# A change to a kernel

A Trainium2 kernel in raw Bass. Each change is traced through the code before it is run; then its result is given, and at the end why.

## The inputs

From the reference program:

~~~python
kernel_name = 'mk_adj_ffn_d1_adj_512_6ccd2b'
~~~

The reference program's inputs, by name, type and shape:

~~~text
x: float32 [3327, 512]
adj: float32 [3327, 3327]
L0_gnn_w: float32 [512, 512]
L0_ffn_gw1: float32 [512, 256]
L0_ffn_gb1: float32 [256]
L0_ffn_gw2: float32 [256, 8]
L0_ffn_gb2: float32 [8]
L0_ffn_we1: float32 [8, 512, 1024]
L0_ffn_be1: float32 [8, 1024]
L0_ffn_we2: float32 [8, 1024, 512]
L0_ffn_be2: float32 [8, 512]
~~~

## The kernel

This version passes the check below. Parts that the changes do not touch are left out, as marked.

~~~python
import concourse.bass as bass
from concourse import mybir
from contextlib import ExitStack
F32 = mybir.dt.float32
F32R = mybir.dt.float32r
BF16 = mybir.dt.bfloat16
I32 = mybir.dt.int32
U32 = mybir.dt.uint32
ALU = mybir.AluOpType
ACT = mybir.ActivationFunctionType
AX = mybir.AxisListType
P = 128
N_TOK = 3327
NT = -(-N_TOK // P)
NP = NT * P
D = 512
DC = D // P
GH = 256
GC = GH // P
E = 8
H = 1024
HC = H // P
TOP_K = 2
EPS = 1e-5
S_ROWS = 256
SJ = S_ROWS // P
CAP = -(-NP // S_ROWS) * S_ROWS
STEPS = (TOP_K * NP + E * (S_ROWS - 1)) // S_ROWS
DUMMY = NP
ROWS = NP + S_ROWS
SLOTS = (E + 1) * CAP
CW = 512
CT = CW // P
NCH = -(-NP // CW)
RING = 4
def build(nc, x, adj, adj_t, w, gw1, gb1, gw2, gb2, we1, be1, we2, be2, out):
    ctx = ExitStack()
    with ctx:
        arena = [-(-nc.sbuf_base // 32) * 32]
        def at(name, shape, dt):
            n = 1
            for k in shape[1:]:
                n *= k
            size = -(-n * (2 if dt == BF16 else 4) // 32) * 32
            t = nc.alloc_sbuf_tensor_at(name, shape, dt, offset=arena[0])
            arena[0] += size
            return t
        def sem(name):
            return ctx.enter_context(nc.semaphore(name))
        ident = at("ident", [P, P], F32)
# ... lines 51 to 106 left out
        pay = at("pay", [P, 2, 2, TOP_K, 2], I32)
# ... lines 108 to 117 left out
        HALF = NP // 2
# ... lines 119 to 123 left out
        def over(name, shape, dt, place):
            return nc.alloc_sbuf_tensor_at(name, shape, dt, offset=place)
# ... lines 126 to 137 left out
        PRE = SLOTS // P
# ... lines 139 to 157 left out
        bank = [ctx.enter_context(nc.psum_tensor(f"bank{b}", [P, 512], F32)) for b in range(8)]
        BY, BG, BS = 4, 6, 7
        L_AT, R_AT, C_AT = 0, 32, 64
        m_dram = nc.dram_tensor("m_dram", (P, CT, D), F32).ap()
        xln = nc.dram_tensor("xln", (ROWS, D), F32).ap()
        lists = nc.dram_tensor("lists", (SLOTS, 2), I32).ap()
# ... lines 164 to 180 left out
        bank_full = sem("bank_full")
        bank_read = sem("bank_read")
        late_st = sem("late_st")
        late_ld = sem("late_ld")
        m_full = sem("m_full")
        w_hi_done = sem("w_hi_done")
        w_lo_done = sem("w_lo_done")
        mt_ready = sem("mt_ready")
        mt_hi_done = sem("mt_hi_done")
        mt_lo_done = sem("mt_lo_done")
        y_ready = sem("y_ready")
        neg_done = sem("neg_done")
        exp_done = sem("exp_done")
        x1_done = sem("x1_done")
        mv2_done = sem("mv2_done")
        rstd2_done = sem("rstd2_done")
# ... lines 197 to 200 left out
        xt_hi_done = sem("xt_hi_done")
        xt_lo_done = sem("xt_lo_done")
        g_ready = sem("g_ready")
        g_done = sem("g_done")
        l_ready = sem("l_ready")
        lc_done = sem("lc_done")
        le_done = sem("le_done")
        pd_done = sem("pd_done")
        pe2_done = sem("pe2_done")
        mask_done = sem("mask_done")
        r_ready = sem("r_ready")
        route_done = sem("route_done")
        list_st = sem("list_st")
        sched_done = sem("sched_done")
        dve_own = sem("dve_own")
        pool_own = sem("pool_own")
        phase1 = sem("phase1")
        lg_ld = sem("lg_ld")
        ly_ld = sem("ly_ld")
        w1_ld = [sem(f"w1_ld{i}") for i in range(4)]
        w2_ld = [sem(f"w2_ld{i}") for i in range(4)]
        be1_ld = sem("be1_ld")
        be2_ld = sem("be2_ld")
        xg_ld = sem("xg_ld")
        xe_ready = sem("xe_ready")
# ... lines 226 to 241 left out
        LATE = 3
        M_AT = {0: 0, 1: 1, 2: 2, LATE: 1, 4: 0, 5: 2, 6: 0}
        turns = [((2, 3), 0, 3), ((0, 1), 0, 6), ((2, 3), 3, 9), ((0, 1), 6, 12), ((2, 3), 9, 15),
                 ((0, 1), 12, 18), ((2, 3), 15, 21), ((0, 1), 18, NT), ((2, 3), 21, NT)]
        units = []
        for cs, j0, j1 in turns:
            units += [(0, j, c, j == j0, j == j1 - 1) for j in range(j0, j1) for c in cs]
        for g in range(1, NCH - 3):
            units += [(g, j, g + 3, j == 0, j == NT - 1) for j in range(NT)]
        NU = len(units)
        N_PAIR = NT // 2
        FIRST = next(u for u, v in enumerate(units) if v[0] == 1)
        def chunk_tiles(c):
            return min(CT, NT - c * CT)
        def bank_no(g, c, i):
            return (c % 2 * CT if g == 0 else 0) + i
        full = [(u, v[2], i) for u, v in enumerate(units) if v[4] for i in range(chunk_tiles(v[2]))]
        number = {(u, i): n + 1 for n, (u, c, i) in enumerate(full)}
        def before_bank(u, b):
            ns = [n + 1 for n, (v, c, i) in enumerate(full) if v < u and bank_no(units[v][0], c, i) == b]
            return ns[-1] if ns else 0
        last_turn = {c: u for u, c, i in full}
        first_turn = {}
        for u, c, i in full:
            first_turn.setdefault(c, u)
        need = {}
        for u, v in enumerate(units):
            need.setdefault(v[1], u)
        row_at = {}
        for j in range(NT):
            row_at.setdefault(max(0, min(4 * (j - 2), need[j] - 2)), []).append(j)
        pair_at, spread = {}, {}
        for p in range(N_PAIR):
            ready = last_turn[2 * p // CT] + 2
            before = pair_at[p - 1] + 5 * spread[p - 1] if p else 0
            pair_at[p] = max(ready, before, FIRST + 1)
            spread[p] = 2 if units[min(pair_at[p], NU - 1)][2] == NCH - 1 else 1
        pair_at[N_PAIR - 1] = NU + 3
        STAGE = {"mt": 0, "y0": 1, "elu0": 2, "y1": 3, "xt0": 4, "elu1": 4, "norm1": 5, "xt1": 6, "gate": 7,
                 "logit": 8, "rank": 9}
        def stage_at(p, name):
            return pair_at[p] + STAGE[name] * spread[p]
        REACT = RING
        def events(stages, shift):
            found = {}
            for p in range(N_PAIR):
                for name, fn in stages:
                    found.setdefault(stage_at(p, name) + shift, []).append((fn, p))
            return found
        def run(found, u):
            for fn, p in found.pop(u, ()):
                fn(p)
        def finish(found):
            for u in sorted(found):
                run(found, u)
        def dinv(t):
            return rs[:, t, 1:2]
        def wait_unit(eng, u):
            if units[u][4]:
                eng.wait_ge(bank_full, number[u, chunk_tiles(units[u][2]) - 1])
            else:
                eng.wait_ge(unit_done, sum(1 for v in units[:u + 1] if not v[4]))
        def m_tile(t):
            return m_raw[:, M_AT[t // CT], t % CT, :]
        block = ctx.enter_context(nc.Block())
        @block.sync
        def _(sp):
            def load_rows(j):
                if j >= 2:
                    sp.wait_ge(xn_done, j - 1)
                sp.dma_start(x_in[:, j % 2, :], x[j * P:(j + 1) * P, :]).then_inc(x_ld[j % 2], 16)
                for h in range(2):
                    n = 2 * j + h
                    if n >= 3:
                        sp.wait_ge(deg_done, n - 2)
                    sp.dma_start(row_in[:, n % 3, :], adj[j * P:(j + 1) * P, h * HALF:(h + 1) * HALF])\
                      .then_inc(row_ld[n % 3], 16)
            def load_weights():
                sp.wait_ge(deg_done, 2 * NT)
                sp.dma_start(w_raw[:, :, :], w.rearrange("(c p) n -> p c n", p=P)).then_inc(w_ld, 16)
                sp.dma_start(gw1_raw[:, :, :], gw1.rearrange("(c p) n -> p c n", p=P)).then_inc(w_ld, 16)
            def load_pair_x(p):
                for q in range(2):
                    if p == 0:
                        sp.wait_ge(xn_done, NT - 1 + q)
                    else:
                        sp.wait_ge(x1_st[q], 16 * p)
                        sp.wait_ge(xl_done, 2 * p - 1 + q)
                    t = 2 * p + q
                    sp.dma_start(x_in[:, q, :], x[t * P:(t + 1) * P, :]).then_inc(x_ld[q], 16)
            def load_late():
                sp.wait_ge(late_st, 16)
                sp.wait_ge(x1_done, 2 * CT)
                sp.dma_start(m_raw[:, M_AT[LATE], :, :], m_dram).then_inc(late_ld, 16)
            post = events([("y0", load_pair_x)], 4)
            post.setdefault(stage_at(3, "rank") + 1, []).append((lambda p: load_late(), None))
            post.setdefault(need[NT - 1] + 8, []).append((lambda p: load_weights(), None))
            for u, (g, j, c, first, last) in enumerate(units):
                run(post, u)
                if u == 0:
                    load_rows(0)
                for jj in row_at.get(u, ()):
                    if jj + 1 < NT:
                        load_rows(jj + 1)
                if u >= RING:
                    sp.wait_ge(a_lo_done, u - RING + 1)
                n = chunk_tiles(c) * P
                sp.dma_start(a_raw[:, u % RING, 0:n],
                             adj_t[j * P:(j + 1) * P, c * CW:c * CW + n]).then_inc(a_ld[u % RING], 16)
                if u == 3:
                    sp.dma_start(gw2_sb[:, :, :], gw2.rearrange("(c p) n -> p c n", p=P)).then_inc(const_ld, 16)
                    sp.dma_start(gb1_sb[:, :], gb1).then_inc(const_ld, 16)
                    sp.dma_start(gb2_sb[:, :], gb2.partition_broadcast(P)).then_inc(const_ld, 16)
            finish(post)
            sp.wait_ge(phase1, 2)
            def step_loads(s, first):
# ... lines 358 to 383 left out
        def _(pool):
            own = [0]
            def link(ins):
                own[0] += 1
                ins.then_inc(pool_own, 1)
                pool.wait_ge(pool_own, own[0])
            pool.memset(ident[:, :], 0.0).then_inc(pool_own, 1)
            pool.memset(ones[:, :], 1.0).then_inc(pool_own, 1)
            pool.memset(ones_bf[:, :], 1.0).then_inc(pool_own, 1)
# ... lines 393 to 415 left out
            def norm_scale(j):
                k = j % 2
                pool.wait_ge(mv_done, j + 1)
                pool.wait_ge(deg_done, 2 * j + 2)
                link(pool.tensor_tensor(pk[:, k, 0:1], mv[:, j, 1:2], ln_add[:, 0:1], ALU.add))
                link(pool.tensor_tensor(deg1[:, k, :], deg[:, j, 0:1], deg[:, j, 1:2], ALU.add))
                link(pool.tensor_tensor(pk[:, k, 1:2], deg1[:, k, :], ln_add[:, 1:2], ALU.add))
                link(pool.tensor_tensor(rs[:, j, :], pk[:, k, :], ln_pow[:, :], ALU.pow))
                pool.tensor_tensor(scl[:, j:j + 1], rs[:, j, 0:1], rs[:, j, 1:2], ALU.mult).then_inc(scl_done, 1)
            def add_self(c):
                for i in range(chunk_tiles(c)):
                    t = c * CT + i
                    m = m_late[:, i, :] if c == LATE else m_tile(t)
                    pool.wait_ge(bank_read, number[last_turn[c], i])
                    if first_turn[c] != last_turn[c]:
                        link(pool.tensor_tensor(m, m, xs_hi[:, t, :].bitcast(F32), ALU.add))
                    pool.tensor_tensor(m, m, xs_lo[:, t, :].bitcast(F32), ALU.add).then_inc(m_full, 1)
                if c == LATE:
                    pool.wait_ge(m_full, (LATE + 1) * CT)
                    pool.dma_start(m_dram, m_late[:, :, :]).then_inc(late_st, 16)
            def norm2(p, q):
                for t in (2 * p + q,):
                    pool.wait_ge(mv2_done, t + 1)
                    link(pool.tensor_tensor(pk2[:, q, :], mv2[:, q, 1:2], ln_add[:, 0:1], ALU.add))
                    pool.tensor_tensor(rstd2[:, q, :], pk2[:, q, :], ln_pow[:, 0:1], ALU.pow).then_inc(rstd2_done, 1)
                    pool.dma_start(out[t * P:(t + 1) * P, :], x_in[:, q, :]).then_inc(x1_st[q], 16)
            def store_rows(p, q):
                for t in (2 * p + q,):
                    pool.wait_ge(xl_done, t + 1)
                    pool.dma_start(xln[t * P:(t + 1) * P, :], x_n[:, q, :]).then_inc(xln_st[q], 16)
            def scatter_lists(p):
                pool.wait_ge(route_done, p + 1)
                if p == 0:
                    pool.wait_ge(pre_st, 48)
                for q in range(2):
                    for k in range(TOP_K):
                        pool.indirect_dma_start(
                            out=lists[:, :], out_offset=bass.IndirectOffsetOnAxis(
                                ap=slot[:, p % 2, q, k:k + 1].bitcast(U32), axis=0),
                            in_=pay[:, p % 2, q, k, :], in_offset=None).then_inc(list_st, 16)
            for j in range(NT):
                norm_scale(j)
            work = []
            for c in range(NCH):
                work.append((last_turn[c] + REACT, 0, add_self, (c,)))
            for p in range(N_PAIR):
                work.append((stage_at(p, "elu0") + REACT, 1, norm2, (p, 0)))
                work.append((stage_at(p, "y1") + REACT, 2, store_rows, (p, 0)))
                work.append((stage_at(p, "elu1") + REACT, 1, norm2, (p, 1)))
                work.append((stage_at(p, "norm1") + REACT, 2, store_rows, (p, 1)))
                work.append((stage_at(p, "rank") + REACT, 3, scatter_lists, (p,)))
            for _, _, fn, args in sorted(work, key=lambda v: v[:2]):
                fn(*args)
            pool.wait_ge(list_st, 16 * 2 * TOP_K * N_PAIR)
            for q in range(2):
                pool.wait_ge(x1_st[q], 16 * N_PAIR)
                pool.wait_ge(xln_st[q], 16 * N_PAIR)
            pool.nop().then_inc(phase1, 1)
            pool.wait_ge(phase1, 2)
            def load_for_y(s):
                row = pool.value_load(sched[0:1, s, 0:1], min_val=0, max_val=SLOTS - S_ROWS)
                ex = pool.value_load(sched[0:1, s, 1:2], min_val=0, max_val=E - 1)
                pool.dma_start(list_y[:, :, :], lists[bass.ds(row, S_ROWS), :]
                               .rearrange("(p j) c -> p j c", p=P)).then_inc(ly_ld, 16)
                pool.dma_start(be2_sb[:, :], be2[bass.ds(ex, 1), :]
                               .rearrange("o n -> (o n)").partition_broadcast(P)).then_inc(be2_ld, 16)
            def gather(s, first):
                pool.wait_ge(lg_ld, 16 * s + 16)
                if not first:
                    pool.wait_ge(xe_ready, SJ * s)
                pool.sem_inc(waited, 1)
                for jj in range(SJ):
                    pool.indirect_dma_start(
                        out=x_g[:, jj, :], out_offset=None, in_=xln[:, :],
                        in_offset=bass.IndirectOffsetOnAxis(
                            ap=list_g[:, jj, 0:1].bitcast(U32), axis=0)).then_inc(xg_ld, 16)
            def add_rows(s):
                for jj in range(SJ):
                    pool.wait_ge(yw_done, SJ * s + jj + 1)
                    pool.sem_inc(waited, 1)
                    pool.indirect_dma_start(
                        out=out[:, :], out_offset=bass.IndirectOffsetOnAxis(
                            ap=list_y[:, jj, 0:1].bitcast(U32), axis=0),
                        in_=y_sb[:, jj, :], in_offset=None, compute_op=ALU.add).then_inc(y_add, 16)
                    pool.wait_ge(y_add, 16 * (SJ * s + jj + 1))
            gather(0, True)
# ... lines 502 to 511 left out
        def _(act):
            def evac_mt(p, q):
                t = 2 * p + q
                act.wait_ge(mt_ready, t + 1)
                if t > 0:
                    act.wait_ge(y_ready, t)
                act.activation(mt_hi[:, :, :], bank[BY + q][:, :].rearrange("p (c n) -> p c n", c=DC),
                               ACT.Copy).then_inc(mt_hi_done, 1)
            def exp_neg(p, q):
                t = 2 * p + q
                act.wait_ge(neg_done, t + 1)
                act.activation(m_tile(t), m_tile(t), ACT.Exp).then_inc(exp_done, 1)
            def evac_xt(p, q):
                if p == 0 and q == 0:
                    act.wait_ge(late_st, 16)
                act.wait_ge(xt_ready, 2 * p + q + 1)
                act.activation(xt_hi[:, :, q * P:(q + 1) * P],
                               bank[BG][:, :].rearrange("p (c n) -> p c n", c=DC),
                               ACT.Copy).then_inc(xt_hi_done, 1)
            def relu_gate(p):
                act.wait_ge(g_ready, p + 1)
                act.wait_ge(const_ld, 48)
                for hb in range(GC):
                    act.activation(g_t[:, hb, :], bank[BG][:, hb * 256:(hb + 1) * 256], ACT.Relu,
                                   bias=gb1_sb[:, hb:hb + 1]).then_inc(g_done, 1)
            def exp_logits(p):
                act.wait_ge(lc_done, p + 1)
                act.activation(le[:, :, :], lc[:, :, :], ACT.Exp).then_inc(le_done, 1)
                act.wait_ge(pd_done, p + 1)
                act.activation(pe2[:, :], pd[:, :], ACT.Exp).then_inc(pe2_done, 1)
            post = events([("mt", lambda p: evac_mt(p, 0)), ("y0", lambda p: evac_mt(p, 1)),
                           ("y0", lambda p: exp_neg(p, 0)), ("y1", lambda p: exp_neg(p, 1)),
                           ("xt0", lambda p: evac_xt(p, 0)), ("xt1", lambda p: evac_xt(p, 1)),
                           ("gate", relu_gate), ("logit", exp_logits)], REACT)
            def split_weights(_):
                act.wait_ge(w_ld, 32)
                act.activation(w_hi[:, :, :], w_raw[:, :, :], ACT.Copy).then_inc(w_hi_done, 1)
                act.activation(gw1_hi[:, :, :], gw1_raw[:, :, :], ACT.Copy).then_inc(w_hi_done, 1)
            post.setdefault(FIRST - 4, []).append((split_weights, None))
            def degree(j):
                for n in (2 * j, 2 * j + 1):
                    act.wait_ge(row_ld[n % 3], 16 * (n // 3 + 1))
                    act.activation(row_in[:, n % 3, :], row_in[:, n % 3, :], ACT.Copy,
                                   accum_out=deg[:, j, n % 2:n % 2 + 1]).then_inc(deg_done, 1)
            def xs_split(j):
                act.wait_ge(xn_done, j + 1)
                act.activation(xs_hi[:, j, :], x_n[:, j % 2, :], ACT.Copy).then_inc(xs_hi_done, 1)
            degree(0)
            for u, (g, j, c, first, last) in enumerate(units):
                run(post, u)
                for jj in row_at.get(u, ()):
                    xs_split(jj)
                    if jj + 1 < NT:
                        degree(jj + 1)
                n = chunk_tiles(c) * P
                act.wait_ge(a_ld[u % RING], 16 * (u // RING + 1))
                if u >= RING:
                    wait_unit(act, u - RING)
                act.activation(a_hi[:, u % RING, 0:n], a_raw[:, u % RING, 0:n], ACT.Copy).then_inc(a_hi_done, 1)
            finish(post)
            act.wait_ge(phase1, 2)
            def w1_split(s, m, first):
                act.wait_ge(w1_ld[m], 16 * s + 16)
                if not first:
                    act.wait_ge(h_ready, HC * (s - 1) + 2 * m + 2)
                act.activation(w1_hi[:, :, m * 256:(m + 1) * 256], w1_raw[:, :, m * 256:(m + 1) * 256],
                               ACT.Copy).then_inc(w1_hi_done, 1)
            def w2_split(s, m, first):
                act.wait_ge(w2_ld[m], 16 * s + 16)
                if not first:
                    if m < 3:
                        act.wait_ge(w2_used, 3 * (s - 1) + m + 1)
                    else:
                        act.wait_ge(ye_ready, SJ * s)
                act.activation(w2_hi[:, 2 * m:2 * m + 2, :], w2_raw[:, 2 * m:2 * m + 2, :],
                               ACT.Copy).then_inc(w2_hi_done, 1)
            def xe_split(s):
                for jj in range(SJ):
                    act.wait_ge(xe_ready, SJ * s + jj + 1)
                    act.activation(xe_hi[:, :, jj * P:(jj + 1) * P],
                                   bank[jj][:, :].rearrange("p (c n) -> p c n", c=DC),
                                   ACT.Copy).then_inc(xe_hi_done, 1)
            def step(s, nxt):
# ... lines 595 to 620 left out
        def _(dve):
            own = [0]
            def link(ins):
                own[0] += 1
                ins.then_inc(dve_own, 1)
                dve.wait_ge(dve_own, own[0])
# ... lines 627 to 631 left out
            link(dve.tensor_copy(base[:, :], base0[:, :]))
            def stats(j):
                dve.wait_ge(x_ld[j % 2], 16 * (j // 2 + 1))
                link(dve.bn_stats(stat6[:, j % 2, :], x_in[:, j % 2, :]))
                dve.bn_aggr(mv[:, j, :], stat6[:, j % 2, :]).then_inc(mv_done, 1)
            def xs_make(j):
                dve.wait_ge(scl_done, j + 1)
                dve.wait_ge(mv_done, j + 1)
                if j >= 2:
                    dve.wait_ge(xs_lo_done, j - 1)
                dve.tensor_scalar(x_n[:, j % 2, :], x_in[:, j % 2, :], mv[:, j, 0:1], scl[:, j:j + 1],
                                  ALU.subtract, ALU.mult).then_inc(xn_done, 1)
            def xs_rest(j):
                dve.wait_ge(xs_hi_done, j + 1)
                dve.tensor_tensor(xs_lo[:, j, :], x_n[:, j % 2, :], xs_hi[:, j, :].bitcast(F32),
                                  ALU.subtract).then_inc(xs_lo_done, 1)
            def read_banks(u):
                g, _, c, _, _ = units[u]
                for i in range(chunk_tiles(c)):
# ... lines 651 to 656 left out
                    if first_turn[c] == last_turn[c]:
                        dve.tensor_tensor(m, src, xs_hi[:, t, :].bitcast(F32), ALU.add).then_inc(bank_read, 1)
                    elif u == first_turn[c]:
                        dve.tensor_copy(m, src).then_inc(bank_read, 1)
                    else:
                        dve.tensor_tensor(m, m, src, ALU.add).then_inc(bank_read, 1)
            def mt_rest(p, q):
                dve.wait_ge(mt_hi_done, 2 * p + q + 1)
                dve.tensor_tensor(mt_lo[:, :, :], bank[BY + q][:, :].rearrange("p (c n) -> p c n", c=DC),
                                  mt_hi[:, :, :].bitcast(F32), ALU.subtract).then_inc(mt_lo_done, 1)
            def neg_part(p, q):
                t = 2 * p + q
                dve.wait_ge(y_ready, t + 1)
                dve.tensor_scalar(m_tile(t), bank[BY + q][:, :], dinv(t), 0.0,
                                  ALU.mult, ALU.min).then_inc(neg_done, 1)
            def elu(p, q):
                t = 2 * p + q
                dve.wait_ge(exp_done, t + 1)
                link(dve.tensor_scalar(m_tile(t), m_tile(t), -1.0, None, ALU.add))
                link(dve.scalar_tensor_tensor(m_tile(t), bank[BY + q][:, :], dinv(t), m_tile(t),
                                              ALU.mult, ALU.max))
                dve.wait_ge(x_ld[q], 16 * (NT // 2 + p + 1))
                dve.tensor_tensor(x_in[:, q, :], m_tile(t), x_in[:, q, :], ALU.add).then_inc(x1_done, 1)
                dve.wait_ge(x1_done, t + 1)
                link(dve.bn_stats(stat6[:, q, :], x_in[:, q, :]))
                dve.bn_aggr(mv2[:, q, :], stat6[:, q, :]).then_inc(mv2_done, 1)
            def norm(p, q):
                t = 2 * p + q
                dve.wait_ge(rstd2_done, t + 1)
                dve.wait_ge(mv2_done, t + 1)
                if p > 0:
                    dve.wait_ge(xln_st[q], 16 * p)
                dve.tensor_scalar(x_n[:, q, :], x_in[:, q, :], mv2[:, q, 0:1], rstd2[:, q, :],
                                  ALU.subtract, ALU.mult).then_inc(xl_done, 1)
            def xt_rest(p, q):
                dve.wait_ge(xt_hi_done, 2 * p + q + 1)
                dve.tensor_tensor(xt_lo[:, :, q * P:(q + 1) * P],
                                  bank[BG][:, :].rearrange("p (c n) -> p c n", c=DC),
                                  xt_hi[:, :, q * P:(q + 1) * P].bitcast(F32),
                                  ALU.subtract).then_inc(xt_lo_done, 1)
            def experts(p):
                dve.wait_ge(l_ready, p + 1)
                dve.wait_ge(const_ld, 48)
                link(dve.tensor_tensor(lg[:, :, :], bank[BS][:, L_AT:L_AT + 2 * E].rearrange("p (q e) -> p q e", q=2),
                                       gb2_sb[:, :].unsqueeze(1).to_broadcast([P, 2, E]), ALU.add))
                link(dve.tensor_reduce(lmax[:, :], lg[:, :, :], AX.X, ALU.max))
                dve.tensor_tensor(lc[:, :, :], lg[:, :, :], lmax[:, :].unsqueeze(2).to_broadcast([P, 2, E]),
                                  ALU.subtract).then_inc(lc_done, 1)
# ... lines 705 to 709 left out
                for q in range(2):
                    link(dve.max(top[:, q, :], prob[:, q, :]))
                dve.tensor_tensor(pd[:, :], top[:, :, 1], top[:, :, 0], ALU.subtract).then_inc(pd_done, 1)
                for q in range(2):
                    link(dve.max_index(topi[:, q, :], top[:, q, :], prob[:, q, :]))
                link(dve.tensor_copy(topf[:, :, :], topi[:, :, :]))
                for q in range(2):
                    for k in range(TOP_K):
                        link(dve.tensor_scalar(hot[:, q, k, :], cols8[:, :], topf[:, q, k:k + 1], None, ALU.is_equal))
                dve.tensor_tensor(mask[:, :, :], hot[:, :, 0, :], hot[:, :, 1, :], ALU.add).then_inc(mask_done, 1)
                dve.wait_ge(pe2_done, p + 1)
                link(dve.tensor_scalar(pden[:, :], pe2[:, :], 1.0, None, ALU.add))
                link(dve.reciprocal(wts[:, :, 0], pden[:, :]))
                link(dve.tensor_tensor(wts[:, :, 1], wts[:, :, 0], pe2[:, :], ALU.mult))
            def slots(p):
                b = p % 2
                dve.wait_ge(r_ready, p + 1)
                link(dve.tensor_tensor(rb[:, :, :], bank[BS][:, R_AT:R_AT + 2 * E].rearrange("p (q e) -> p q e", q=2),
                                       base[:, :].unsqueeze(1).to_broadcast([P, 2, E]), ALU.add))
                link(dve.tensor_tensor(pick[:, :, :, :], hot[:, :, :, :],
                                       rb[:, :, :].unsqueeze(2).to_broadcast([P, 2, TOP_K, E]), ALU.mult))
                link(dve.tensor_reduce(slotf[:, :, :], pick[:, :, :, :], AX.X, ALU.add))
                if p >= 2:
                    dve.wait_ge(list_st, 16 * 2 * TOP_K * (p - 1))
                link(dve.tensor_copy(slot[:, b, :, :], slotf[:, :, :]))
                link(dve.tensor_copy(pay[:, b, :, :, 0],
                                     tok_id[:, 2 * p:2 * p + 2].unsqueeze(2).to_broadcast([P, 2, TOP_K])))
                link(dve.tensor_copy(pay[:, b, :, :, 1].bitcast(F32), wts[:, :, :]))
                dve.tensor_tensor(base[:, :], base[:, :], bank[BS][:, C_AT:C_AT + E], ALU.add).then_inc(route_done, 1)
                dve.wait_ge(route_done, p + 1)
            def rest_weights(_):
                dve.wait_ge(w_hi_done, 2)
                dve.tensor_tensor(w_lo[:, :, :], w_raw[:, :, :], w_hi[:, :, :].bitcast(F32),
                                  ALU.subtract).then_inc(w_lo_done, 1)
                dve.tensor_tensor(gw1_lo[:, :, :], gw1_raw[:, :, :], gw1_hi[:, :, :].bitcast(F32),
                                  ALU.subtract).then_inc(w_lo_done, 1)
            post = events([("mt", lambda p: mt_rest(p, 0)), ("y0", lambda p: neg_part(p, 0)),
                           ("y0", lambda p: mt_rest(p, 1)), ("elu0", lambda p: elu(p, 0)),
                           ("y1", lambda p: neg_part(p, 1)), ("y1", lambda p: norm(p, 0)),
                           ("xt0", lambda p: xt_rest(p, 0)), ("elu1", lambda p: elu(p, 1)),
                           ("norm1", lambda p: norm(p, 1)), ("xt1", lambda p: xt_rest(p, 1)),
                           ("logit", experts), ("rank", slots)], REACT)
            for u in sorted({v for v, _, _ in full}):
                end = u + 1 if units[u][0] == 0 and u + 1 in {v for v, _, _ in full} else u
                post.setdefault(end + RING - 1, []).append((read_banks, u))
            post.setdefault(FIRST - 4, []).append((rest_weights, None))
            stats(0)
            for u, (g, j, c, first, last) in enumerate(units):
                run(post, u)
                for jj in row_at.get(u, ()):
                    if jj + 1 < NT:
                        stats(jj + 1)
                    xs_make(jj)
                    xs_rest(jj)
                n = chunk_tiles(c) * P
                dve.wait_ge(a_hi_done, u + 1)
                dve.tensor_tensor(a_lo[:, u % RING, 0:n], a_raw[:, u % RING, 0:n],
                                  a_hi[:, u % RING, 0:n].bitcast(F32), ALU.subtract).then_inc(a_lo_done, 1)
            finish(post)
            link(dve.tensor_tensor(cnt[:, :], base[:, :], base0[:, :], ALU.subtract))
            link(dve.tensor_scalar(tiles_i[:, :], cnt[:, :], float(S_ROWS - 1), None, ALU.add))
            link(dve.tensor_scalar(tiles_i[:, :], tiles_i[:, :], S_ROWS.bit_length() - 1, None,
                                   ALU.logical_shift_right))
            link(dve.tensor_copy(tiles_f[:, :], tiles_i[:, :]))
# ... lines 774 to 783 left out
            link(dve.tensor_tensor(s_t[:, :], s_i[:, :], s_t[:, :], ALU.subtract))
            link(dve.tensor_scalar(s_t[:, :], s_t[:, :], float(S_ROWS), None, ALU.mult))
            link(dve.tensor_scalar(s_r[:, :, 1], s_e[:, :], float(E - 1), None, ALU.min))
            link(dve.tensor_scalar(s_r[:, :, 0], s_e[:, :], float(CAP), None, ALU.mult))
            link(dve.tensor_tensor(s_r[:, :, 0], s_r[:, :, 0], s_t[:, :], ALU.add))
            dve.tensor_copy(sched[:, :, :], s_r[:, :, :]).then_inc(phase1, 1)
            dve.wait_ge(phase1, 2)
            def w1_rest(s, m):
                dve.wait_ge(w1_hi_done, 4 * s + m + 1)
                dve.tensor_tensor(w1_lo[:, :, m * 256:(m + 1) * 256], w1_raw[:, :, m * 256:(m + 1) * 256],
                                  w1_hi[:, :, m * 256:(m + 1) * 256].bitcast(F32),
                                  ALU.subtract).then_inc(w1_lo_done, 1)
            def w2_rest(s, m):
                dve.wait_ge(w2_hi_done, 4 * s + m + 1)
                dve.tensor_tensor(w2_lo[:, 2 * m:2 * m + 2, :], w2_raw[:, 2 * m:2 * m + 2, :],
                                  w2_hi[:, 2 * m:2 * m + 2, :].bitcast(F32),
                                  ALU.subtract).then_inc(w2_lo_done, 1)
            def xe_rest(s):
                for jj in range(SJ):
                    dve.wait_ge(xe_hi_done, SJ * s + jj + 1)
                    dve.tensor_tensor(xe_lo[:, :, jj * P:(jj + 1) * P],
                                      bank[jj][:, :].rearrange("p (c n) -> p c n", c=DC),
                                      xe_hi[:, :, jj * P:(jj + 1) * P].bitcast(F32),
                                      ALU.subtract).then_inc(xe_lo_done, 1)
            def weigh(s, first):
                dve.wait_ge(be2_ld, 16 * s + 16)
                dve.wait_ge(ly_ld, 16 * s + 16)
                for jj in range(SJ):
                    dve.wait_ge(ye_ready, SJ * s + jj + 1)
                    if not first:
                        dve.wait_ge(y_add, 16 * (SJ * (s - 1) + jj + 1))
                    dve.tensor_tensor(y_sb[:, jj, :], bank[6 + jj][:, :], be2_sb[:, :], ALU.add).then_inc(yb_done, 1)
                    dve.wait_ge(yb_done, SJ * s + jj + 1)
                    dve.tensor_scalar(y_sb[:, jj, :], y_sb[:, jj, :], list_y[:, jj, 1:2].bitcast(F32), None,
                                      ALU.mult).then_inc(yw_done, 1)
            def step(s, nxt, earlier):
                for m in range(4):
                    dve.wait_ge(h_hi_done, 4 * s + m + 1)
                    dve.tensor_tensor(h_lo[:, 2 * m:2 * m + 2, :], bank[2 + m][:, :].rearrange("p (k n) -> p k n", k=2),
                                      h_hi[:, 2 * m:2 * m + 2, :].bitcast(F32), ALU.subtract).then_inc(h_lo_done, 1)
                    if m == 0 and earlier > 0:
                        weigh(s - 1, earlier == 1)
                    if nxt:
# ... lines 827 to 836 left out
            step(0, True, 0)
            step(1, True, 1)
            with dve.Fori(2, STEPS - 1) as s:
                step(s, True, 2)
            step(STEPS - 1, False, 2)
            weigh(STEPS - 1, False)
        @block.tensor
        def _(pe):
            def three(dst, a_h, a_l, b_h, b_l, start, stop):
                pe.matmul(dst, a_h, b_h, start=start, stop=False)
                pe.matmul(dst, a_h, b_l, start=False, stop=False)
                return pe.matmul(dst, a_l, b_h, start=False, stop=stop)
            def transpose_m(p):
                for q in range(2):
                    t = 2 * p + q
                    if t // CT == LATE:
                        pe.wait_ge(late_ld, 16)
                    else:
                        pe.wait_ge(m_full, t + 1)
                    if p == 0:
                        pe.wait_ge(bank_read, before_bank(NU, BY + 3))
                    else:
                        pe.wait_ge(x1_done, t - 1)
                    for d in range(DC):
                        last = pe.transpose(bank[BY + q][:, d * P:(d + 1) * P],
                                            m_tile(t)[:, d * P:(d + 1) * P], ident[:, :])
                    last.then_inc(mt_ready, 1)
            def project(p, q):
                t = 2 * p + q
                pe.wait_ge(mt_lo_done, t + 1)
                pe.wait_ge(w_lo_done, 2)
                for d in range(DC):
                    last = three(bank[BY + q][:, :], mt_hi[:, d, :], mt_lo[:, d, :],
                                 w_hi[:, d, :], w_lo[:, d, :], d == 0, d == DC - 1)
                last.then_inc(y_ready, 1)
            def transpose_x(p, q):
                t = 2 * p + q
                pe.wait_ge(xl_done, t + 1)
                pe.wait_ge(xt_lo_done, t)
                if p > 0:
                    pe.wait_ge(g_done, GC * p)
                for d in range(DC):
                    last = pe.transpose(bank[BG][:, d * P:(d + 1) * P], x_n[:, q, d * P:(d + 1) * P],
                                        ident[:, :])
                last.then_inc(xt_ready, 1)
            def gate(p):
                pe.wait_ge(xt_lo_done, 2 * p + 2)
                for hb in range(GC):
                    for d in range(DC):
                        last = three(bank[BG][:, hb * 256:(hb + 1) * 256],
                                     gw1_hi[:, d, hb * P:(hb + 1) * P], gw1_lo[:, d, hb * P:(hb + 1) * P],
                                     xt_hi[:, d, :], xt_lo[:, d, :], d == 0, d == DC - 1)
                last.then_inc(g_ready, 1)
            def logits(p):
                pe.wait_ge(g_done, GC * (p + 1))
                pe.wait_ge(const_ld, 48)
                if p > 0:
                    pe.wait_ge(route_done, p)
                for q in range(2):
                    for hb in range(GC):
                        last = pe.matmul(bank[BS][:, L_AT + q * E:L_AT + (q + 1) * E], g_t[:, hb, q * P:(q + 1) * P],
                                         gw2_sb[:, hb, :], start=hb == 0, stop=hb == GC - 1)
                last.then_inc(l_ready, 1)
            def ranks(p):
                pe.wait_ge(mask_done, p + 1)
                r = bank[BS]
                pe.matmul(r[:, R_AT:R_AT + E], upper[:, :], mask[:, 0, :], start=True, stop=True)
                pe.matmul(r[:, R_AT + E:R_AT + 2 * E], upper[:, :], mask[:, 1, :], start=True, stop=False)
                pe.matmul(r[:, R_AT + E:R_AT + 2 * E], ones_bf[:, :], mask[:, 0, :], start=False, stop=True)
                pe.matmul(r[:, C_AT:C_AT + E], ones_bf[:, :], mask[:, 0, :], start=True, stop=False)
                pe.matmul(r[:, C_AT:C_AT + E], ones_bf[:, :], mask[:, 1, :], start=False,
                          stop=True).then_inc(r_ready, 1)
            post = events([("mt", transpose_m), ("y0", lambda p: project(p, 0)), ("y1", lambda p: project(p, 1)),
                           ("xt0", lambda p: transpose_x(p, 0)), ("xt1", lambda p: transpose_x(p, 1)), ("gate", gate), ("logit", logits), ("rank", ranks)], 0)
            pe.wait_ge(consts, 1)
            for u, (g, j, c, first, closes) in enumerate(units):
                pe.wait_ge(xs_lo_done, j + 1)
                pe.wait_ge(a_lo_done, u + 1)
                k = u % RING
                for i in range(chunk_tiles(c)):
                    b = bank_no(g, c, i)
                    if first and before_bank(u, b):
                        pe.wait_ge(bank_read, before_bank(u, b))
                    last = three(bank[b][:, :], a_hi[:, k, i * P:(i + 1) * P], a_lo[:, k, i * P:(i + 1) * P],
                                 xs_hi[:, j, :], xs_lo[:, j, :], first, closes)
                    if closes:
                        last.then_inc(bank_full, 1)
                if not closes:
                    last.then_inc(unit_done, 1)
                run(post, u)
            finish(post)
            pe.wait_ge(phase1, 2)
            def transpose_xe(s, first):
                if not first:
                    pe.wait_ge(xe_lo_done, SJ * s)
                for jj in range(SJ):
                    pe.wait_ge(xg_ld, 16 * (SJ * s + SJ))
                    for d in range(DC):
                        last = pe.transpose(bank[jj][:, d * P:(d + 1) * P], x_g[:, jj, d * P:(d + 1) * P],
                                            ident[:, :])
                    last.then_inc(xe_ready, 1)
            def step(s, nxt, first):
                pe.wait_ge(xe_lo_done, SJ * s + SJ)
                for k in range(HC):
# ... lines 941 to 944 left out
                    for d in range(DC):
                        last = three(bank[2 + k // 2][:, k % 2 * 256:k % 2 * 256 + 256],
                                     w1_hi[:, d, k * P:(k + 1) * P], w1_lo[:, d, k * P:(k + 1) * P],
                                     xe_hi[:, d, :], xe_lo[:, d, :], d == 0, d == DC - 1)
                    last.then_inc(h_ready, 1)
                if nxt:
                    transpose_xe(s + 1, False)
                if not first:
                    pe.wait_ge(yw_done, SJ * s)
                for k in range(HC):
# ... lines 955 to 957 left out
                    for jj in range(SJ):
                        last = three(bank[6 + jj][:, :], h_hi[:, k, jj * P:(jj + 1) * P], h_lo[:, k, jj * P:(jj + 1) * P],
                                     w2_hi[:, k, :], w2_lo[:, k, :], k == 0, k == HC - 1)
                        if k == HC - 1:
                            last.then_inc(ye_ready, 1)
                        elif k % 2 and jj == SJ - 1:
                            last.then_inc(w2_used, 1)
            transpose_xe(0, True)
            step(0, True, True)
# ... lines 967 to 969 left out
def kernel(x, adj, L0_gnn_w, L0_ffn_gw1, L0_ffn_gb1, L0_ffn_gw2, L0_ffn_gb2, L0_ffn_we1, L0_ffn_be1,
# ... lines 971 to 994 left out
    args = [nc.dram_tensor(n, a.shape, mb.dt.from_np(a.dtype), kind="ExternalInput").ap() for n, a in arrays.items()]
    args.append(nc.dram_tensor("out_rows", (ROWS, D), F32, kind="ExternalOutput").ap())
# ... lines 997 to 1000 left out
~~~

## The check

Each version is built for the chip and then run in the instruction-level simulator with its race detector on. The run must end, and the outputs must be finite and agree with the reference within bounds. A version can fail by a data race, a semaphore race, a deadlock, NaN or inf, wrong values, a read of memory that it has not written, or a refusal by the build. The simulator fills memory that was never written with NaN and refuses most reads of bytes that still belong to an earlier tile.

## Change 1, to the kernel above

~~~diff
--- before.py
+++ after.py
@@ -210,7 +210,7 @@
         mask_done = sem("mask_done")
         r_ready = sem("r_ready")
         route_done = sem("route_done")
-        list_st = sem("list_st")
+        list_st = [sem(f"list_st{q}") for q in range(2)]
         sched_done = sem("sched_done")
         dve_own = sem("dve_own")
         pool_own = sem("pool_own")
@@ -267,9 +267,11 @@
         need = {}
         for u, v in enumerate(units):
             need.setdefault(v[1], u)
-        row_at = {}
+        row_at, xs_at = {}, {}
         for j in range(NT):
-            row_at.setdefault(max(0, min(4 * (j - 2), need[j] - 2)), []).append(j)
+            u = need[j] if j < 3 else min(4 * (j - 2) + 1, need[j])
+            xs_at.setdefault(u, []).append(j)
+            row_at.setdefault(max(0, u - 1), []).append(j)
         pair_at, spread = {}, {}
         for p in range(N_PAIR):
             ready = last_turn[2 * p // CT] + 2
@@ -277,8 +279,8 @@
             pair_at[p] = max(ready, before, FIRST + 1)
             spread[p] = 2 if units[min(pair_at[p], NU - 1)][2] == NCH - 1 else 1
         pair_at[N_PAIR - 1] = NU + 3
-        STAGE = {"mt": 0, "y0": 1, "elu0": 2, "y1": 3, "xt0": 4, "elu1": 4, "norm1": 5, "xt1": 6, "gate": 7,
-                 "logit": 8, "rank": 9}
+        STAGE = {"mt0": 0, "mt1": 1, "y0": 1, "elu0": 2, "y1": 3, "elu1": 4, "norm1": 5, "xt0": 5, "xt1": 7,
+                 "gate": 8, "logit": 9, "rank": 10}
         def stage_at(p, name):
             return pair_at[p] + STAGE[name] * spread[p]
         REACT = RING
@@ -338,11 +340,8 @@
             post.setdefault(need[NT - 1] + 8, []).append((lambda p: load_weights(), None))
             for u, (g, j, c, first, last) in enumerate(units):
                 run(post, u)
-                if u == 0:
-                    load_rows(0)
                 for jj in row_at.get(u, ()):
-                    if jj + 1 < NT:
-                        load_rows(jj + 1)
+                    load_rows(jj)
                 if u >= RING:
                     sp.wait_ge(a_lo_done, u - RING + 1)
                 n = chunk_tiles(c) * P
@@ -452,7 +451,7 @@
                         pool.indirect_dma_start(
                             out=lists[:, :], out_offset=bass.IndirectOffsetOnAxis(
                                 ap=slot[:, p % 2, q, k:k + 1].bitcast(U32), axis=0),
-                            in_=pay[:, p % 2, q, k, :], in_offset=None).then_inc(list_st, 16)
+                            in_=pay[:, p % 2, q, k, :], in_offset=None).then_inc(list_st[p % 2], 16)
             for j in range(NT):
                 norm_scale(j)
             work = []
@@ -466,8 +465,8 @@
                 work.append((stage_at(p, "rank") + REACT, 3, scatter_lists, (p,)))
             for _, _, fn, args in sorted(work, key=lambda v: v[:2]):
                 fn(*args)
-            pool.wait_ge(list_st, 16 * 2 * TOP_K * N_PAIR)
             for q in range(2):
+                pool.wait_ge(list_st[q], 16 * 2 * TOP_K * ((N_PAIR + 1 - q) // 2))
                 pool.wait_ge(x1_st[q], 16 * N_PAIR)
                 pool.wait_ge(xln_st[q], 16 * N_PAIR)
             pool.nop().then_inc(phase1, 1)
@@ -539,7 +538,7 @@
                 act.activation(le[:, :, :], lc[:, :, :], ACT.Exp).then_inc(le_done, 1)
                 act.wait_ge(pd_done, p + 1)
                 act.activation(pe2[:, :], pd[:, :], ACT.Exp).then_inc(pe2_done, 1)
-            post = events([("mt", lambda p: evac_mt(p, 0)), ("y0", lambda p: evac_mt(p, 1)),
+            post = events([("mt0", lambda p: evac_mt(p, 0)), ("mt1", lambda p: evac_mt(p, 1)),
                            ("y0", lambda p: exp_neg(p, 0)), ("y1", lambda p: exp_neg(p, 1)),
                            ("xt0", lambda p: evac_xt(p, 0)), ("xt1", lambda p: evac_xt(p, 1)),
                            ("gate", relu_gate), ("logit", exp_logits)], REACT)
@@ -556,13 +555,12 @@
             def xs_split(j):
                 act.wait_ge(xn_done, j + 1)
                 act.activation(xs_hi[:, j, :], x_n[:, j % 2, :], ACT.Copy).then_inc(xs_hi_done, 1)
-            degree(0)
             for u, (g, j, c, first, last) in enumerate(units):
                 run(post, u)
                 for jj in row_at.get(u, ()):
+                    degree(jj)
+                for jj in xs_at.get(u, ()):
                     xs_split(jj)
-                    if jj + 1 < NT:
-                        degree(jj + 1)
                 n = chunk_tiles(c) * P
                 act.wait_ge(a_ld[u % RING], 16 * (u // RING + 1))
                 if u >= RING:
@@ -730,7 +728,7 @@
                                        rb[:, :, :].unsqueeze(2).to_broadcast([P, 2, TOP_K, E]), ALU.mult))
                 link(dve.tensor_reduce(slotf[:, :, :], pick[:, :, :, :], AX.X, ALU.add))
                 if p >= 2:
-                    dve.wait_ge(list_st, 16 * 2 * TOP_K * (p - 1))
+                    dve.wait_ge(list_st[b], 16 * 2 * TOP_K * (p // 2))
                 link(dve.tensor_copy(slot[:, b, :, :], slotf[:, :, :]))
                 link(dve.tensor_copy(pay[:, b, :, :, 0],
                                      tok_id[:, 2 * p:2 * p + 2].unsqueeze(2).to_broadcast([P, 2, TOP_K])))
@@ -743,22 +741,20 @@
                                   ALU.subtract).then_inc(w_lo_done, 1)
                 dve.tensor_tensor(gw1_lo[:, :, :], gw1_raw[:, :, :], gw1_hi[:, :, :].bitcast(F32),
                                   ALU.subtract).then_inc(w_lo_done, 1)
-            post = events([("mt", lambda p: mt_rest(p, 0)), ("y0", lambda p: neg_part(p, 0)),
-                           ("y0", lambda p: mt_rest(p, 1)), ("elu0", lambda p: elu(p, 0)),
+            post = events([("mt0", lambda p: mt_rest(p, 0)), ("y0", lambda p: neg_part(p, 0)),
+                           ("mt1", lambda p: mt_rest(p, 1)), ("elu0", lambda p: elu(p, 0)),
                            ("y1", lambda p: neg_part(p, 1)), ("y1", lambda p: norm(p, 0)),
                            ("xt0", lambda p: xt_rest(p, 0)), ("elu1", lambda p: elu(p, 1)),
                            ("norm1", lambda p: norm(p, 1)), ("xt1", lambda p: xt_rest(p, 1)),
                            ("logit", experts), ("rank", slots)], REACT)
             for u in sorted({v for v, _, _ in full}):
-                end = u + 1 if units[u][0] == 0 and u + 1 in {v for v, _, _ in full} else u
-                post.setdefault(end + RING - 1, []).append((read_banks, u))
+                post.setdefault(u + RING - 1, []).append((read_banks, u))
             post.setdefault(FIRST - 4, []).append((rest_weights, None))
-            stats(0)
             for u, (g, j, c, first, last) in enumerate(units):
                 run(post, u)
                 for jj in row_at.get(u, ()):
-                    if jj + 1 < NT:
-                        stats(jj + 1)
+                    stats(jj)
+                for jj in xs_at.get(u, ()):
                     xs_make(jj)
                     xs_rest(jj)
                 n = chunk_tiles(c) * P
@@ -846,21 +842,20 @@
                 pe.matmul(dst, a_h, b_h, start=start, stop=False)
                 pe.matmul(dst, a_h, b_l, start=False, stop=False)
                 return pe.matmul(dst, a_l, b_h, start=False, stop=stop)
-            def transpose_m(p):
-                for q in range(2):
-                    t = 2 * p + q
-                    if t // CT == LATE:
-                        pe.wait_ge(late_ld, 16)
-                    else:
-                        pe.wait_ge(m_full, t + 1)
-                    if p == 0:
-                        pe.wait_ge(bank_read, before_bank(NU, BY + 3))
-                    else:
-                        pe.wait_ge(x1_done, t - 1)
-                    for d in range(DC):
-                        last = pe.transpose(bank[BY + q][:, d * P:(d + 1) * P],
-                                            m_tile(t)[:, d * P:(d + 1) * P], ident[:, :])
-                    last.then_inc(mt_ready, 1)
+            def transpose_m(p, q):
+                t = 2 * p + q
+                if t // CT == LATE:
+                    pe.wait_ge(late_ld, 16)
+                else:
+                    pe.wait_ge(m_full, t + 1)
+                if p == 0:
+                    pe.wait_ge(bank_read, before_bank(NU, BY + 3))
+                else:
+                    pe.wait_ge(x1_done, t - 1)
+                for d in range(DC):
+                    last = pe.transpose(bank[BY + q][:, d * P:(d + 1) * P],
+                                        m_tile(t)[:, d * P:(d + 1) * P], ident[:, :])
+                last.then_inc(mt_ready, 1)
             def project(p, q):
                 t = 2 * p + q
                 pe.wait_ge(mt_lo_done, t + 1)
@@ -906,7 +901,8 @@
                 pe.matmul(r[:, C_AT:C_AT + E], ones_bf[:, :], mask[:, 0, :], start=True, stop=False)
                 pe.matmul(r[:, C_AT:C_AT + E], ones_bf[:, :], mask[:, 1, :], start=False,
                           stop=True).then_inc(r_ready, 1)
-            post = events([("mt", transpose_m), ("y0", lambda p: project(p, 0)), ("y1", lambda p: project(p, 1)),
+            post = events([("mt0", lambda p: transpose_m(p, 0)), ("mt1", lambda p: transpose_m(p, 1)),
+                           ("y0", lambda p: project(p, 0)), ("y1", lambda p: project(p, 1)),
                            ("xt0", lambda p: transpose_x(p, 0)), ("xt1", lambda p: transpose_x(p, 1)), ("gate", gate), ("logit", logits), ("rank", ranks)], 0)
             pe.wait_ge(consts, 1)
             for u, (g, j, c, first, closes) in enumerate(units):
~~~

### Trace

**Step 1. The hunks.**
- H1: `list_st` becomes two semaphores, indexed by pair parity.
- H2: `row_at` is recomputed and `xs_at` is new.
- H3: `STAGE` splits `mt` into `mt0`=0 and `mt1`=1; `xt0` 4→5, `xt1` 6→7, `gate`, `logit`, `rank` +1.
- H4: SP calls `load_rows(jj)` at `row_at` (`x_in`, `row_in`, `xn_done`, `deg_done`).
- H5, H6: Pool scatters increment `list_st[p % 2]`; the final wait is per parity.
- H7, H8: ACT event names; `degree` at `row_at`, `xs_split` at `xs_at`.
- H9: the DVE `slots` wait uses `list_st[b]`.
- H10: DVE event names; `read_banks(u)` at `u + 3`; `stats` at `row_at`, `xs_make`/`xs_rest` at `xs_at`.
- H11, H12: `transpose_m(p, q)` per tile, at `mt0` and `mt1`; banks 4, 5.

`experts`, `read_banks`, `step`, `step_loads` and `kernel` are partly left out; nothing is assumed of those lines.

**Step 2. Numbers.** NT=26, NCH=7, N_PAIR=13. Turn units: 0–5, 6–17, 18–29, 30–41, 42–53, 54–65, 66–77, 78–93, 94–103. FIRST=104, NU=182.
`need`: j0,1,2 = 0,2,4; j3,4,5 = 12,14,16; j6,7,8 = 24,26,28; j9–11 = 36,38,40; j12–14 = 48,50,52; j21–25 = 84–92.
`xs_at`: j0,1,2 = 0,2,4; then 4j−7: j3=5, j4=9, j5=13, j12=41, j23=85, j24=89 (need 90), j25=min(93,92)=92.
`row_at`: 0,1,3,4,8,12,…,88,91. Every `xs_at[j]` ≤ `need[j]`.

**Step 3. Do the row waits have earlier producers?** `load_rows(j)` waits `xn_done >= j-1`, made by `xs_make(j-2)`, and `deg_done >= n-2`.
- j=2 at unit 3: `xs_make(0)` at unit 0. n=4,5 need `deg_done` 2,3 from `degree(0)`, `degree(1)` at units 0,1.
- j=3 at unit 4: `xs_make(1)` at unit 2; `deg_done` 4,5 from units 1,3.
- j=25 at unit 91: `xs_make(23)` at 85.

`xs_make(j)` needs `scl_done` j+1, hence `stats(j)` and `degree(j)`. For j=0 both sit in unit 0 ahead of the `xs_at` loop; otherwise one unit earlier. Unit 4 holds row 3 and xs 2: `stats(3)` needs `load_rows(3)`, which needs only units up to 3. No cycle here.
PE at unit u waits `xs_lo_done >= j+1`, issued by DVE before `a_lo(u)`. ACT `wait_unit(act, u - RING)` looks four units back. `x_n[:, j % 2]` keeps `xs_lo_done >= j-1`, and `xs_rest` follows `xs_hi_done`. The removed `load_rows(0)`, `degree(0)`, `stats(0)` carry their waits inside the functions, which now run at unit 0.

**Step 4. `list_st` counts.** Each pair posts 4×16=64. Parity 0 has pairs 0,2,…,12, seven of them: `(13+1-0)//2`=7. Parity 1 has six: `13//2`=6. `slots(2)` waits `list_st[0] >= 64`, `slots(3)` `list_st[1] >= 64`, `slots(12)` 384 = pairs 0…10. Can pair p's scatters fill the count? They wait `route_done >= p+1`, raised at the end of `slots(p)`. The count is therefore exactly the earlier pairs of that parity.

**Step 5. `read_banks` order.** A closing turn ends at units u, u+1. Before, both reads sat at u+4; now at u+3 and u+4, still ascending, so `bank_read` follows `number`. `read_banks(4)` at unit 7 depends on PE unit 4, which needs `a_lo(4)`, issued earlier. PE unit 18 reuses the banks after reads at 7, 8. Closed.

**Step 6. Pair schedule.** `last_turn`: c0=92, c1=93, c2=102, c3=103, c4=129, c5=155, c6=181. `pair_at`: 105,110,115,120,125,130,135,140,145,150. p10: ready 157, unit 157 has c=6, spread 2. p11=167, spread 2. p12=185; its spread came from 183, `units[181]`, also 2.
With A=`pair_at[p]`, spread 1, PE runs (after unit u): A mt0; A+1 mt1, project0; A+3 project1; A+5 xt0; A+7 xt1; A+8 gate; A+9 logit; A+10 rank. The next pair adds A+5 mt0, A+6 mt1. DVE, ACT, Pool are shifted by 4.

**Step 7. Cycle through the a-ring?** A DVE event at index X+4 precedes `a_lo(X+4)`; PE post X needs only `a_lo(X)`. A PE post at Y may thus wait on DVE events at index ≤ Y+1 freely, and on later ones if what precedes them needs nothing after PE's position; an index up to Y+4 is reachable, since `a_hi(Y+3)` needs unit Y−1.
- `project(p,0)` at A+1 needs `mt_rest(p,0)` at A+4: reachable.
- `transpose_x(p,0)` at A+5 needs `norm(p,0)` at A+7, after `neg_part(p,1)`, which needs project1 at A+3: done.
- `mt0(p+1)` at A+5 needs `x1_done >= 2p+1`, `elu(p,0)` at A+6.
- `mt1(p+1)` at A+6 needs `elu(p,1)` at A+8.
- `transpose_x(p,1)` at A+7 needs `norm(p,1)` and `xt_rest(p,0)`, both at A+9.

**Step 8. Index A+9 on each engine.** DVE order follows p, then the stage list: `slots(p-1)` (rank: A−5+10+4=A+9), `xt_rest(p,0)`, `norm(p,1)`, `mt_rest(p+1,0)`. `slots(p-1)` needs `ranks(p-1)` at PE A+5, first in that post. `ranks(p-1)` needs `experts(p-1)` at DVE A+8, ahead of `elu(p,1)`; it needs `logits(p-1)` at PE A+4, and ACT `exp_logits(p-1)` at A+8. ACT reaches A+8 after `a_hi(A+7)`, needing unit A+3, and SP's load, needing `a_lo(A+3)`. `logits(p-1)` needs `relu_gate(p-1)` at ACT A+7, before `exp_neg(p,1)`; gate ran at A+3. ACT A+9: `evac_xt(p,0)`, then `evac_mt(p+1,0)`, waiting `y_ready >= 2p+2` from A+3. All resolve.

**Step 9. SP and Pool.** `load_pair_x(p)` sits at A+5 and waits `xl_done >= 2p` for q=1, `norm(p-1,1)` at DVE A+4, after `slots(p-2)` and `xt_rest(p-1,0)`, which need PE post A. Reachable. `load_late` moves to 120+10+1=131 and needs `x1_done >= 8` (`elu(3,1)`, DVE 128); `transpose_m(6,0)` needs it at 135. Pool at A+9: `store_rows(p,1)` (key 2) precedes `scatter_lists(p-1)`; it needs `norm(p,1)`, behind `slots(p-1)`, which waits on scatter p−3, issued at A−1. `add_self(4)` at 133 needs `read_banks(129)` at DVE 132. `add_self(3)` at 107 gives `late_st`.

**Step 10. Spread 2.** PE: p9 150–160; p10 157,159,163, xt0 167, xt1 171, gate 173, logit 175, rank 177; p11 xt0 177, gate 183, rank 187; p12 mt0 185. `transpose_x(10,0)` follows gate(9) at 158. `transpose_x(11,0)` at 177 needs `relu_gate(10)` at ACT 177. `transpose_m(10,0)` at 157 needs `m_full` 21: `add_self(5)` at Pool 159, `read_banks(155)` at DVE 158. Pool before it: `store_rows(9,0)` at 157; at 159 key 0 is first. Order holds.

**Step 11. Races on banks and buffers.** Bank 4+q: `transpose_m` waits `x1_done >= t-1`, after `elu(t-2)` read it. ACT then DVE reads are ordered by `mt_hi_done`, `project` by `mt_lo_done`. `mt_hi` rewrite waits `y_ready >= t`, which follows `mt_rest(t-1)` through `project`. Bank 6: `xt_lo_done >= t`, `g_done`. `xt_hi` rewrite follows `g_done >= GC*p`. `x_n[:, q]` rewrite in `norm(p,q)` against `transpose_x(p-1,q)`: `xt_rest(p-1,1)` sits at A+6 and `norm(p,0)` at A+7, `norm(p,1)` at A+9, so DVE has passed `xt_hi_done`, which follows `xt_ready`. For p=10→11: `xt_rest(10,1)` 175, `norm(11,0)` 177. `hot` rewrite: `slots(p-1)` at A+9 precedes `experts(p)` at A+13, with links. Bank 7 keeps `route_done`, `mask_done`.

**Step 12. Weighing.** No cycle, miscount or unordered access was found, and no space changes. The riskiest new access is `norm` rewriting `x_n[:, q]` now that the transposes run later; `dve.wait_ge(xt_hi_done, 2 * p + q + 1)` in the earlier `xt_rest` closes it. A deadlock through unprinted waits remains the residual risk. The version should pass.

Verdict before the run: it passes the check (chance of passing: 80 in 100).

### Result

The version passed the check.

## Why change 1 passed

A near version failed with a semaphore race:

~~~text
SemaphoreRace: DVE (I-5111) waits for semaphore $157 list_st >= 704, which can be met by Pool (I-1617) (incremented it to 656), Pool (I-1620) (incremented it to 672), Pool (I-1623) (incremented it to 688), Pool (I-1626) (incremented it to 704) and also by Pool (I-1634) (incremented it to 720), Pool (I-1637) (incremented it to 736), Pool (I-1640) (incremented it to 752), Pool (I-1643) (incremented it to 768): on hardware the wait may pass after either.
~~~

From that version to this one:

~~~diff
--- before.py
+++ after.py
@@ -211,5 +211,5 @@
         r_ready = sem("r_ready")
         route_done = sem("route_done")
-        list_st = sem("list_st")
+        list_st = [sem(f"list_st{q}") for q in range(2)]
         sched_done = sem("sched_done")
         dve_own = sem("dve_own")
@@ -452,5 +452,5 @@
                             out=lists[:, :], out_offset=bass.IndirectOffsetOnAxis(
                                 ap=slot[:, p % 2, q, k:k + 1].bitcast(U32), axis=0),
-                            in_=pay[:, p % 2, q, k, :], in_offset=None).then_inc(list_st, 16)
+                            in_=pay[:, p % 2, q, k, :], in_offset=None).then_inc(list_st[p % 2], 16)
             for j in range(NT):
                 norm_scale(j)
@@ -466,6 +466,6 @@
             for _, _, fn, args in sorted(work, key=lambda v: v[:2]):
                 fn(*args)
-            pool.wait_ge(list_st, 16 * 2 * TOP_K * N_PAIR)
             for q in range(2):
+                pool.wait_ge(list_st[q], 16 * 2 * TOP_K * ((N_PAIR + 1 - q) // 2))
                 pool.wait_ge(x1_st[q], 16 * N_PAIR)
                 pool.wait_ge(xln_st[q], 16 * N_PAIR)
@@ -729,5 +729,5 @@
                 link(dve.tensor_reduce(slotf[:, :, :], pick[:, :, :, :], AX.X, ALU.add))
                 if p >= 2:
-                    dve.wait_ge(list_st, 16 * 2 * TOP_K * (p - 1))
+                    dve.wait_ge(list_st[b], 16 * 2 * TOP_K * (p // 2))
                 link(dve.tensor_copy(slot[:, b, :, :], slotf[:, :, :]))
                 link(dve.tensor_copy(pay[:, b, :, :, 0],
~~~

The weak place is the wait in `slots` before `slot[:, b]` and `pay[:, b]` are rewritten.

In the near version, `dve.wait_ge(list_st, 16 * 2 * TOP_K * (p - 1))` gives 704 at p=12. The counts 656–704 match pair 10's four scatters (I-1617 to I-1626), and 720–768 match pair 11's (I-1634 to I-1643). Either set can fill the count. The Trainium skill, "DMA: Bandwidth & Descriptors", states the rule, and the message agrees: DMAs in flight on one semaphore can fill each other's count, so the page gives each in-flight slot its own; sharing one is still safe where the increments that the wait does not count are ordered after the wait or after those it counts.

Here `dve.wait_ge(list_st[b], 16 * 2 * TOP_K * (p // 2))` gives 384 at p=12, which is pairs 0, 2, …, 10. Pair 11 increments the other semaphore. Pair 12's scatters wait for `route_done >= 13`, raised after this wait.

The passing kernel has the shared semaphore too. Its likely protection (not run): with `rank` 9, Pool issues pair 10's scatters at index 179, before `store_rows(11, 1)` at 181, whose `xln_st` `norm(12, 1)` waits on. The same page says that GpSimd-issued DMAs post from all 16 engines, each increment landing after that engine's earlier writes. With `rank` 10 the scatters sort at 181, behind that store.

On a chip. No chip run of this version is shown, and a pass in the simulator leaves that open.

The trace in hindsight. Step 4 decided it: 384 at `slots(12)`, 7 and 6 pairs per parity, and `route_done` holding back pair p's own scatters all recount correctly. One statement in step 5 is false: PE unit 18 is not the first to reuse the banks. `bank_no` gives chunks 2 and 0 the same banks 0–3, and chunks 3 and 1 the same banks 4–7, so PE units 6 and 7 already wait for the reads at DVE 7 and 8. Those indices are reachable, since `a_hi(6)` and `a_hi(7)` need only units 2 and 3, so step 5's conclusion stands. Step 10 leaves out `norm2(9, 1)` at 158, which also precedes `add_self(5)` on Pool; it needs only `elu(9, 1)` at DVE 158, which is reachable from PE post 157.

Step 12 named the `x_n[:, q]` rewrite as the riskiest access, while the near version's run points to `list_st`. The trace did not ask whether moving `rank` to 10 made the split necessary. Step 5 rested partly on left-out lines of `read_banks`, and step 8 on those of `experts`. The pass settles the doubt about a deadlock through unprinted waits for the simulator only.

To carry over. When a stage shift reorders DMAs on the Pool queue, recheck each cumulative wait on a semaphore shared by two in-flight slots, at the last trip in particular: list every DMA that can have been issued before the wait, and confirm that only the intended ones can reach the count.
